# A change to a kernel

A Trainium2 kernel in Tile for eight cores. Each change is traced through the code before it is run; then its result is given, and at the end why.

## The reference

~~~python
import numpy as np
import jax
import jax.numpy as jnp
def _softmax(x, axis=-1):
    return jax.nn.softmax(x, axis=axis)
def _gelu(x):
    return jax.nn.gelu(x, approximate=True)
def _silu(x):
    return jax.nn.silu(x)
def _sigmoid(x):
    return jax.nn.sigmoid(x)
def _layernorm(x, axis=-1, eps=1e-05):
    m = jnp.mean(x, axis=axis, keepdims=True)
    v = jnp.var(x, axis=axis, keepdims=True)
    return (x - m) / jnp.sqrt(v + eps)
def _scatter_add(tgt, idx, src, axis=0):
    return tgt.at[idx].add(src)
def _segment_sum(src, seg, n):
    return jax.ops.segment_sum(src, seg, n)
kernel_name = 'mk_adaln_d1_jaxref_r4_969ac7'
def setup_float32(seed: int=0):
    np.random.seed(seed)
    _w = jnp.asarray
    def _L0_attn_setup():
        import jax, jax.numpy as jnp
        import numpy as np
        HIDDEN = 512
        NUM_HEADS = 16
        HEAD_DIM = HIDDEN // NUM_HEADS
        RANK = 64
        BATCH = 1
        SEQ = 512
        key = jax.random.key(0)
        k1, k2, k3, k4, k5 = jax.random.split(key, 5)
        s_in = 0.02
        return {'hidden_states': jax.random.normal(k1, (BATCH, SEQ, HIDDEN), jnp.float32), 'Wq': jax.random.normal(k2, (RANK, HIDDEN), jnp.float32) * s_in, 'Wk': jax.random.normal(k3, (RANK, HIDDEN), jnp.float32) * s_in, 'Wv': jax.random.normal(k4, (HIDDEN, HIDDEN), jnp.float32) * s_in, 'Wo': jax.random.normal(k5, (HIDDEN, HIDDEN), jnp.float32) * s_in}
    _L0_attn_in = _L0_attn_setup()
    def _L0_ffn_setup():
        import math
        import jax, jax.numpy as jnp
        import numpy as np
        DIM = 512
        RANK = 8
        B, T = (4, 1024)
        def _orthogonal(key, n):
            a = jax.random.normal(key, (n, n), dtype=jnp.float32)
            q, r = jnp.linalg.qr(a)
            q = q * jnp.sign(jnp.diagonal(r))[None, :]
            return q
        key = jax.random.key(0)
        kx, kf = jax.random.split(key)
        x = jax.random.normal(kx, (B, T, DIM), dtype=jnp.float32)
        fkeys = jax.random.split(kf, RANK)
        factors = jnp.stack([_orthogonal(fkeys[r], DIM) * (r + 1) ** (-0.5) for r in range(RANK)])
        bias = jnp.zeros((DIM,), dtype=jnp.float32)
        return {'x': x, 'factors': factors, 'bias': bias}
    _L0_ffn_in = _L0_ffn_setup()
    _L0_c = _w((lambda *s: np.random.randn(*s).astype(np.float32) * 0.05)(4, 512))
    _L0_wmod = _w((lambda *s: np.random.randn(*s).astype(np.float32) * 0.05)(512, 6 * 512) * 512 ** (-0.5))
    _d = {'L0_attn_hidden_states': _L0_attn_in['hidden_states'], 'L0_attn_Wq': _L0_attn_in['Wq'], 'L0_attn_Wk': _L0_attn_in['Wk'], 'L0_attn_Wv': _L0_attn_in['Wv'], 'L0_attn_Wo': _L0_attn_in['Wo'], 'L0_ffn_factors': _L0_ffn_in['factors'], 'L0_ffn_bias': _L0_ffn_in['bias'], 'L0_c': _L0_c, 'L0_wmod': _L0_wmod}
    _x0 = _d['L0_attn_hidden_states']
    _d['L0_attn_hidden_states'] = jax.random.normal(jax.random.fold_in(jax.random.key(0), 1), (4, 1024, 512), dtype=_x0.dtype)
    del _x0
    return _d
def reference_float32(L0_attn_hidden_states, L0_attn_Wq, L0_attn_Wk, L0_attn_Wv, L0_attn_Wo, L0_ffn_factors, L0_ffn_bias, L0_c, L0_wmod):
    def _L0_attn_ref(hidden_states, Wq, Wk, Wv, Wo):
        import jax, jax.numpy as jnp
        import numpy as np
        HIDDEN = 512
        NUM_HEADS = 16
        HEAD_DIM = HIDDEN // NUM_HEADS
        RANK = 64
        BATCH = 1
        SEQ = 512
        b, s, _ = hidden_states.shape
        qf = hidden_states @ Wq.T
        kf = hidden_states @ Wk.T
        head_f = jnp.ones((NUM_HEADS, RANK), hidden_states.dtype)
        scores = jnp.einsum('hr,bir,bjr->bhij', head_f, qf, kf)
        attn = jax.nn.softmax(scores.astype(jnp.float32), axis=-1).astype(hidden_states.dtype)
        v = (hidden_states @ Wv.T).reshape(b, s, NUM_HEADS, HEAD_DIM).transpose(0, 2, 1, 3)
        out = jnp.einsum('bhij,bhjd->bhid', attn, v)
        out = out.transpose(0, 2, 1, 3).reshape(b, s, HIDDEN)
        return out @ Wo.T
    def _L0_ffn_ref(x, factors, bias):
        import math
        import jax, jax.numpy as jnp
        import numpy as np
        DIM = 512
        RANK = 8
        B, T = (4, 1024)
        def _orthogonal(key, n):
            a = jax.random.normal(key, (n, n), dtype=jnp.float32)
            q, r = jnp.linalg.qr(a)
            q = q * jnp.sign(jnp.diagonal(r))[None, :]
            return q
        rank = factors.shape[0]
        mixed = jnp.einsum('btd,rde->bte', x, factors)
        mixed = mixed / math.sqrt(rank) + bias
        return mixed
    x = L0_attn_hidden_states
    mod = (_silu(L0_c) @ L0_wmod).reshape(L0_c.shape[0], 6, 1, -1)
    sa, ca, ga, sb, cb, gb = (mod[:, 0], mod[:, 1], mod[:, 2], mod[:, 3], mod[:, 4], mod[:, 5])
    ga = (2 * (ga >= 0) - 1) * jnp.maximum(jnp.abs(ga), 0.25)
    gb = (2 * (gb >= 0) - 1) * jnp.maximum(jnp.abs(gb), 0.25)
    h = _layernorm(x, axis=-1) * (1 + ca) + sa
    x = x + ga * _L0_attn_ref(h, L0_attn_Wq, L0_attn_Wk, L0_attn_Wv, L0_attn_Wo)
    h = _layernorm(x, axis=-1) * (1 + cb) + sb
    x = x + gb * _L0_ffn_ref(h, L0_ffn_factors, L0_ffn_bias)
    return x
_drawn_inputs = setup_float32
def setup_float32(seed=0):
    import zlib
    import numpy as np
    out = dict(_drawn_inputs(seed))
    spreads = {'L0_ffn_bias': (0.0, 0.877)}
    factors = {'L0_attn_Wq': 7.96, 'L0_attn_Wk': 7.449, 'L0_attn_Wv': 7.243, 'L0_attn_Wo': 7.234}
    for name, (base, spread) in spreads.items():
        noise = np.random.default_rng([zlib.crc32(name.encode()), seed]).standard_normal(out[name].shape)
        drawn = base * np.exp(spread * noise) if base else spread * noise
        out[name] = jnp.asarray(drawn.astype(out[name].dtype))
    for name, factor in factors.items():
        out[name] = (out[name] * factor).astype(out[name].dtype)
    return out
def setup_inputs():
    return {k: jnp.asarray(v).astype(jnp.bfloat16) for k, v in setup_float32(0).items()}
def reference(**inputs):
    out = reference_float32(**{k: v.astype(jnp.float32) for k, v in inputs.items()})
    return jax.tree.map(lambda v: v.astype(jnp.bfloat16), out)
~~~

## The kernel

This version passes the check below.

~~~python
from concourse import bass, mybir
from concourse.libnrt import (
    PhysicalAddress,
    get_dma_mask_from_physical,
    logical_to_physical_core_id,
)
from concourse.kernels.custom_comms.operand import DstId, remote_transfer
from concourse.masks import make_identity
F32 = mybir.dt.float32
BF16 = mybir.dt.bfloat16
F16 = mybir.dt.float16
ALU = mybir.AluOpType
ACTF = mybir.ActivationFunctionType
ET = mybir.EngineType
AX = mybir.AxisListType
P = 128
D = 512
EPS = 1e-5
MAX_SCALE = 64.0
def input_shard_spec():
    cores = ("core_a", "core_b", "hbm")
    return {
        "L0_attn_hidden_states": (("core_a", "core_b"), "hbm", None),
        "L0_attn_Wo": (("core_b", "hbm"), None),
        "L0_ffn_factors": (None, ("core_b", "hbm"), None),
        "L0_wmod": (None, cores),
    }
class Route:
    def __init__(self, arm):
        self.arm = arm
        self.rank = arm.logical % 8
        self.first = arm.logical - self.rank
    def phys(self, rank):
        return logical_to_physical_core_id(self.first + rank, self.arm.node_id_4)
    def mask(self, rank):
        return get_dma_mask_from_physical(self.arm.pa.phys, self.phys(rank))
    def mask_between(self, src, dst):
        return get_dma_mask_from_physical(self.phys(src), self.phys(dst))
    def dst(self, rank):
        pa = PhysicalAddress.from_phys(self.phys(rank))
        return DstId(rid=pa.rid, pnc=pa.pnc)
    def die_masks(self):
        first = self.rank - self.rank % 4
        taken, res = 0, {}
        for k in sorted(
            range(first, first + 4), key=lambda k: (bin(self.mask(k)).count("1"), k)
        ):
            free = self.mask(k) & ~taken
            mine = [e for e in range(16) if free >> e & 1][:4]
            assert len(mine) == 4
            res[k] = sum(1 << e for e in mine)
            taken |= res[k]
        return res
def split(mask, n):
    engines = [e for e in range(16) if mask >> e & 1]
    return [sum(1 << e for e in engines[k::n]) for k in range(n)]
def arms(tc, engines):
    for arm in tc.SwitchCoreId(engines, n=256):
        yield Route(arm)
def kernel(tc, ins, outs):
    nc = tc.nc
    with (
        tc.sbuf_pool(name="const", bufs=1) as cp,
        tc.sbuf_pool(name="work", bufs=2) as wp,
        tc.psum_pool(name="ps", bufs=1) as pp,
        tc.manual_schedule(
            engines={ET.PE, ET.Activation, ET.DVE, ET.Pool, ET.SP}
        ),
    ):
        build(tc, nc, ins, outs[0], cp, wp, pp)
def build(tc, nc, ins, out, cp, wp, pp):
    def ps(tag, shape, dt, name):
        return pp.tile(shape, dt, name=name, tag=tag)
    def sb(shape, dt, name):
        return cp.tile(shape, dt, name=name)
    c_sb = sb([4, D], BF16, "c_sb")
    x_sb = sb([P, 4, D], BF16, "x_sb")
    wm_sb = sb([P, 4, 384], BF16, "wm_sb")
    wqk_sb = sb([P, D], BF16, "wqk_sb")
    wo_sb = sb([P, D], BF16, "wo_sb")
    wv_sb = sb([P, 4, D], BF16, "wv_sb")
    f_sb = sb([P, 8, D], BF16, "f_sb")
    bias_sb = sb([P, D], BF16, "bias_sb")
    x_in = ins["L0_attn_hidden_states"]
    nc.scalar.dma_start(out=c_sb[:], in_=ins["L0_c"][:, :])
    nc.sync.dma_start(out=x_sb[:, 0, :], in_=x_in[0, 0:P, :])
    nc.sync.dma_start(
        out=wm_sb[:], in_=ins["L0_wmod"][:, :].rearrange("(t p) c -> p t c", p=P)
    )
    for t in range(1, 4):
        nc.sync.dma_start(out=x_sb[:, t, :], in_=x_in[0, t * P : (t + 1) * P, :])
    nc.sync.dma_start(out=wqk_sb[0:64, :], in_=ins["L0_attn_Wq"][:, :])
    nc.sync.dma_start(out=wqk_sb[64:128, :], in_=ins["L0_attn_Wk"][:, :])
    nc.sync.dma_start(out=wo_sb[:], in_=ins["L0_attn_Wo"][:, :])
    for h in range(2):
        nc.sync.dma_start(
            out=wv_sb[:, :, h * 256 : (h + 1) * 256],
            in_=ins["L0_attn_Wv"][:, h * 256 : (h + 1) * 256].rearrange("(t p) d -> p t d", p=P),
        )
    id_b = sb([P, P], BF16, "id_b")
    id_h = sb([P, P], F16, "id_h")
    ones_row = sb([1, P], F16, "ones_row")
    ones_col = sb([P, 1], BF16, "ones_col")
    mhalf = sb([P, 4], F32, "mhalf")
    wake = sb([1, 1], F32, "wake")
    make_identity(nc, id_b[:])
    nc.vector.memset(wake[:], 0.0)
    nc.vector.memset(ones_row[:], 1.0)
    nc.vector.memset(ones_col[:], 1.0)
    nc.vector.memset(mhalf[:], -0.5)
    nc.scalar.activation(wake[:], wake[:], ACTF.Exp)
    nc.vector.tensor_copy(id_h[:], id_b[:])
    zeros = sb([P, D], BF16, "zeros")
    nc.vector.memset(zeros[:], 0.0)
    def spin(n):
        idle_ps = ps("x", [P, D], F32, "idle_ps")
        for _ in range(n):
            nc.tensor.matmul(idle_ps[:], lhsT=id_b[:], rhs=zeros[:], start=True, stop=True)
    def load_factors(lo, hi):
        nc.vector.memset(f_sb[0:1, lo:hi, 0:1], 0.0)
        for g in range(lo, hi, 2):
            nc.sync.dma_start(
                out=f_sb[:, g : g + 2, :],
                in_=ins["L0_ffn_factors"][g : g + 2, :, :].rearrange("r d e -> d r e"),
            )
    mrow = sb([1, 3072], F16, "mrow")
    grow = sb([8, 384], BF16, "grow")
    wvo = sb([P, 4, 4, P], BF16, "wvo")
    fsum = sb([P, 4, D], BF16, "fsum")
    ka = [sb([65, D], F16, f"ka{h}") for h in range(2)]
    vp = [sb([P, 4, D], BF16, f"vp{h}") for h in range(2)]
    recv = sb([P, 8, 4, D], BF16, "recv")
    qa = sb([65, D], F16, "qa")
    kb = sb([P, D], F16, "kb")
    q2 = sb([P, D], F16, "q2")
    for h in range(2):
        nc.vector.memset(ka[h][64:65, :], MAX_SCALE)
    shared = [mrow, grow, wvo, fsum, ka[1], kb, vp[1], recv]
    with tc.collective(
        replica_groups=[list(range(8))], shared_outs=[s[:] for s in shared], sems=20
    ) as cc:
        s_mod, s_g, s_f, s_k = cc.sems[0:4]
        s_wvo = cc.sems[4], cc.sems[19]
        s_v = cc.sems[5:8]
        s_o = cc.sems[8:18]
        s_l = cc.sems[18]
        spin(3)
        ct_ps = ps("r", [P, 4, 4], BF16, "ct_ps")
        for t in range(4):
            nc.tensor.transpose(
                ct_ps[:, t, :], c_sb[:, t * P : (t + 1) * P], id_b[0:4, 0:4]
            )
        ce = sb([P, 4, 4], F32, "ce")
        sct = sb([P, 4, 4, 2], BF16, "sct")
        nc.scalar.activation(ce[:], ct_ps[:], ACTF.Exp, scale=-1.0)
        st = sb([P, 4, 6], F32, "st")
        ag = sb([P, 4, 2], F32, "ag")
        rstd = sb([P, 4], F32, "rstd")
        ve = sb([P, 4], F32, "ve")
        xn = sb([P, 4, D], F16, "xn")
        ht = sb([P, 4, D], F16, "ht")
        tps = {}
        def stats(t):
            nc.vector.bn_stats(st[:, t, :], x_sb[:, t, :])
            nc.vector.bn_aggr(ag[:, t, :], st[:, t, :])
        def rsq(sl):
            nc.vector.tensor_scalar_add(ve[:, sl], ag[:, sl, 1], EPS)
            nc.gpsimd.tensor_tensor(
                out=rstd[:, sl], in0=ve[:, sl], in1=mhalf[:, sl], op=ALU.pow
            )
        def norm(t):
            nc.vector.tensor_scalar(
                out=xn[:, t, :], in0=x_sb[:, t, :], scalar1=ag[:, t, 0:1],
                scalar2=rstd[:, t : t + 1], op0=ALU.subtract, op1=ALU.mult,
            )
        def xpose(t):
            h = t // 2
            for n in range(2):
                if (h, n) not in tps:
                    tps[h, n] = ps("oxsy"[2 * h + n], [P, 2, 2, P], F16, f"tp{h}{n}")
            for dt in range(4):
                nc.tensor.transpose(
                    tps[h, dt % 2][:, dt // 2, t % 2, :], xn[:, t, dt * P : (dt + 1) * P], id_h[:]
                )
        stats(0)
        nc.vector.tensor_scalar_add(ce[:], ce[:], 1.0)
        nc.vector.reciprocal(ce[:], ce[:])
        for k in range(2):
            nc.vector.tensor_tensor(out=sct[:, :, :, k], in0=ct_ps[:], in1=ce[:], op=ALU.mult)
        spin(2)
        m_ps = ps("y", [8, 384], F32, "m_ps")
        for t in range(4):
            nc.tensor.matmul(
                m_ps[:], lhsT=sct[:, t, :, :].rearrange("p b k -> p (b k)"),
                rhs=wm_sb[:, t, :], start=t == 0, stop=t == 3,
            )
        spin(2)
        nc.vector.bn_stats(st[:, 1, :], x_sb[:, 1, :])
        nc.vector.bn_stats(st[:, 2, :], x_sb[:, 2, :])
        nc.vector.bn_aggr(ag[:, 1, :], st[:, 1, :])
        rsq(slice(0, 2))
        load_factors(0, 4)
        nc.vector.bn_stats(st[:, 3, :], x_sb[:, 3, :])
        nc.vector.bn_aggr(ag[:, 2, :], st[:, 2, :])
        mv = sb([8, 384], F16, "mv")
        mg = sb([8, 384], BF16, "mg")
        nc.scalar.copy(mv[:], m_ps[:])
        nc.scalar.copy(mg[:], m_ps[:])
        for src, dst, sem, to in (
            (mv, mrow, s_mod, "R S c -> S () (R c)"), (mg, grow, s_g, "R S c -> S R c")
        ):
            inc = cc.remote_dma_broadcast_einops(
                dst[:], src[:], remote_sem=sem, rearrange=to
            )
            cc.wait_inc(sem, inc, acquire=[dst[:]])
        nc.vector.bn_aggr(ag[:, 3, :], st[:, 3, :])
        rsq(slice(2, 4))
        wot = sb([P, 4, P], BF16, "wot")
        wot_ps = ps("s", [P, 4, P], BF16, "wot_ps")
        for ft in range(4):
            nc.tensor.transpose(wot_ps[:, ft, :], wo_sb[:, ft * P : (ft + 1) * P], id_b[:])
        nc.scalar.copy(wot[:], wot_ps[:])
        wqkt = sb([P, 4, P], BF16, "wqkt")
        wq_ps = ps("r", [P, 4, P], BF16, "wq_ps")
        for t in range(4):
            nc.tensor.transpose(wq_ps[:, t, :], wqk_sb[:, t * P : (t + 1) * P], id_b[:])
        nc.scalar.copy(wqkt[:], wq_ps[:])
        norm(0)
        norm(1)
        def send(pairs, local=None):
            for rt in arms(tc, [ET.Pool]):
                for to, src, dsts, sem in pairs:
                    if to == "die":
                        masks = rt.die_masks().items()
                    else:
                        peer = rt.rank ^ 1
                        masks = [(peer, m) for m in split(rt.mask(peer), len(dsts))]
                        assert sum(bin(m).count("1") for _, m in masks) == 16
                    cc.remote_dma_fused(
                        [
                            remote_transfer(
                                dst_ids=[rt.dst(k)], dma_engine_mask=m, remote_sem=sem.sem,
                                src=src, dst=dsts[n % len(dsts)](rt),
                            )
                            for n, (k, m) in enumerate(masks)
                        ],
                        local_sem=local,
                    )
        wvo_my = sb([P, 4, P], BF16, "wvo_my")
        def fuse(h, tag):
            w_ps = ps(tag, [P, 2, P], F32, f"wvo_ps{h}")
            for k in range(2):
                dt = h * 2 + k
                for ft in range(4):
                    nc.tensor.matmul(
                        w_ps[:, k, :], lhsT=wv_sb[:, ft, dt * P : (dt + 1) * P],
                        rhs=wot[:, ft, :], start=ft == 0, stop=ft == 3,
                    )
            dts = slice(h * 2, h * 2 + 2)
            nc.scalar.copy(wvo_my[:, dts, :], w_ps[:])
            send([("die", wvo_my[:, dts, :], [lambda rt: wvo[:, rt.rank % 4, dts, :]], s_wvo[h])], s_l)
            cc.wait_inc(s_wvo[h], 16, acquire=[wvo[:, :, dts, :]])
        one = ones_row[0:1, 0:1]
        mc_ps = ps("r", [P, 4, 4], F32, "mc_ps")
        def columns(k, ch, row, unit):
            for t in range(4):
                o = ch * D + t * P
                nc.tensor.matmul(
                    mc_ps[:, k, t : t + 1], lhsT=row[0:1, o : o + P], rhs=unit,
                    start=True, stop=True,
                )
        fuse(0, "y")
        xpose(0)
        load_factors(4, 8)
        norm(2)
        norm(3)
        xpose(1)
        fuse(1, "t")
        columns(0, 1, mrow, one)
        columns(1, 0, mrow, one)
        xpose(2)
        xpose(3)
        gs = sb([8, 384], BF16, "gs")
        ga = sb([8, 384], BF16, "ga")
        nc.vector.tensor_scalar(
            out=gs[:], in0=grow[:], scalar1=0.0, scalar2=-0.5, op0=ALU.is_ge, op1=ALU.add
        )
        nc.gpsimd.tensor_tensor(out=ga[:], in0=grow[:], in1=gs[:], op=ALU.mult)
        mcol = sb([P, 4, 4], F32, "mcol")
        nc.vector.tensor_scalar_add(mcol[:, 0, :], mc_ps[:, 0, :], 1.0)
        nc.vector.tensor_copy(mcol[:, 1, :], mc_ps[:, 1, :])
        def mod(dt, h):
            nc.vector.tensor_scalar(
                out=ht[:, dt, h * 256 : (h + 1) * 256], in0=tps[h, dt % 2][:, dt // 2, :, :],
                scalar1=mcol[:, 0, dt : dt + 1], scalar2=mcol[:, 1, dt : dt + 1],
                op0=ALU.mult, op1=ALU.add,
            )
        def mod_act(dt, h):
            nc.scalar.activation(
                ht[:, dt, h * 256 : (h + 1) * 256], tps[h, dt % 2][:, dt // 2, :, :],
                ACTF.Identity, bias=mcol[:, 1, dt : dt + 1], scale=mcol[:, 0, dt : dt + 1],
            )
        qk_ps = [ps(tag, [P, 256], F32, f"qk_ps{tag}") for tag in ("t", "o")]
        def queries(h, dts):
            for n, dt in enumerate(dts):
                nc.tensor.matmul(
                    qk_ps[h][:], lhsT=wqkt[:, dt, :], rhs=ht[:, dt, h * 256 : (h + 1) * 256],
                    start=n == 0, stop=n == 3,
                )
        mod(0, 0)
        mod_act(1, 0)
        mod(2, 0)
        mod_act(3, 0)
        nc.vector.tensor_scalar(
            out=ga[:], in0=ga[:], scalar1=0.125, scalar2=4.0, op0=ALU.max, op1=ALU.mult
        )
        nc.vector.tensor_tensor(out=ga[:], in0=ga[:], in1=gs[:], op=ALU.mult)
        mod_act(1, 1)
        mod(0, 1)
        mod_act(3, 1)
        mod(2, 1)
        queries(0, (0, 1, 2, 3))
        columns(2, 4, mrow, one)
        columns(3, 3, mrow, one)
        queries(1, (1, 0, 3, 2))
        g_bc = [sb([P, D], BF16, f"g_bc{k}") for k in range(2)]
        def evac(eng, dst, lo, h, to=0):
            o, a = dst[to : to + 64, h * 256 : (h + 1) * 256], qk_ps[h][lo : lo + 64, :]
            if eng is nc.scalar:
                eng.copy(o, a)
            else:
                eng.tensor_copy(o, a)
        def gate_rows(k, ch):
            first = ch * D // 384
            cut = 384 * (first + 1) - ch * D
            nc.sync.dma_start(
                out=g_bc[k][:, 0:cut],
                in_=ga[first : first + 1, 384 - cut :].unsqueeze(1).to_broadcast([1, P, cut]),
            )
            nc.sync.dma_start(
                out=g_bc[k][:, cut:],
                in_=ga[first + 1 : first + 2, 0 : D - cut].unsqueeze(1).to_broadcast([1, P, D - cut]),
            )
        gate_rows(0, 2)
        f_my = sb([P, D], BF16, "f_my")
        f4 = sb([P, 4, D], F16, "f4")
        f2 = sb([P, 2, D], F16, "f2")
        def add(out_ap, a, b, eng=nc.vector):
            eng.tensor_tensor(out=out_ap, in0=a, in1=b, op=ALU.add)
        add(f4[:, 0, :], f_sb[:, 0, :], f_sb[:, 2, :], nc.gpsimd)
        add(f4[:, 1, :], f_sb[:, 1, :], f_sb[:, 3, :], nc.gpsimd)
        evac(nc.scalar, ka[0], 64, 0)
        evac(nc.vector, ka[0], 64, 1)
        evac(nc.scalar, qa, 0, 0)
        evac(nc.scalar, q2, 0, 0, 64)
        send(
            [
                (
                    "peer", ka[0][0:64, :],
                    [lambda rt: ka[1][0:64, :], lambda rt: kb[64:128, :]], s_k,
                ),
            ]
        )
        cc.wait_inc(s_k, 16, acquire=[ka[1][0:64, :], kb[64:128, :]])
        gate_rows(1, 5)
        nc.vector.memset(bias_sb[0:1, 0:1], 0.0)
        nc.sync.dma_start(
            out=bias_sb[:], in_=ins["L0_ffn_bias"][:].unsqueeze(0).to_broadcast([P, D])
        )
        evac(nc.scalar, qa, 0, 1)
        evac(nc.scalar, q2, 0, 1, 64)
        cbsb = sb([P, 4, P], F16, "cbsb")
        def cb_rows():
            nc.gpsimd.tensor_scalar(
                out=cbsb[:, :, 0:64], in0=mcol[:, 2, :].unsqueeze(2).to_broadcast([P, 4, 64]),
                scalar1=1.0 / D, scalar2=None, op0=ALU.mult,
            )
            nc.gpsimd.tensor_copy(
                cbsb[:, :, 64:128], mcol[:, 3, :].unsqueeze(2).to_broadcast([P, 4, 64])
            )
        add(f4[:, 2:4, :], f4[:, 0:2, :], f_sb[:, 4:6, :])
        for k, plus in ((2, 1.0), (3, 0.0)):
            nc.vector.tensor_scalar(
                out=mcol[:, k, :], in0=mc_ps[:, k, :], scalar1=plus, scalar2=8.0 ** -0.5,
                op0=ALU.add, op1=ALU.mult,
            )
        v_t = {}
        def project(t, dts=range(4)):
            if t not in v_t:
                v_t[t] = ps("xyor"[t], [P, 4, P], F32, f"v_ps{t}")
            for dt in dts:
                nc.tensor.matmul(
                    v_t[t][:], lhsT=ht[:, dt, t * P : (t + 1) * P], rhs=wvo[:, :, dt, :],
                    start=dt == 0, stop=dt == 3,
                )
        def values(t):
            if t not in v_t:
                project(t)
            nc.vector.tensor_tensor(
                out=vp[0][:, t, :], in0=v_t[t][:].rearrange("p a b -> p (a b)"), in1=g_bc[0][:],
                op=ALU.mult,
            )
        def send_values(lo, hi, sem):
            send([("peer", vp[0][:, lo:hi, :], [lambda rt: vp[1][:, lo:hi, :]], sem)], s_l)
            cc.wait_inc(sem, 16, acquire=[vp[1][:, lo:hi, :]])
        s_t = {}
        nms, pts, o_t, r_t, x2s, x2bs, rs2s, h2s = {}, {}, {}, {}, {}, {}, {}, {}
        def scores(i):
            s_ps = ps("sttt"[i], [P, 2, D], F32, f"s_ps{i}")
            for h, (q, k, rows) in enumerate(
                ((qa, ka[0], slice(0, 64)), (q2, kb, slice(64, 128)))
            ):
                nc.tensor.matmul(
                    s_ps[:, h, :], lhsT=q[rows, i * P : (i + 1) * P], rhs=k[rows, :],
                    start=True, stop=True,
                )
            s_t[i] = s_ps
        def row_max(i):
            nm = nms[i] = wp.tile([P, 1], BF16, name="nm")
            nc.vector.tensor_reduce(
                out=nm[:], in_=s_t[i][:], axis=AX.XY, op=ALU.max, negate=True
            )
        def shift(i):
            rows = ps("toox"[i], [P, P], F32, f"shift_ps{i}")
            nc.tensor.matmul(
                rows[:], lhsT=nms[i][:].to_broadcast([P, P]), rhs=id_b[:], start=True, stop=True
            )
            nc.scalar.mul(qa[64:65, i * P : (i + 1) * P], rows[0:1, :], 1.0 / MAX_SCALE)
        t_t, rinvs = {}, {}
        def probs(i, jts=range(8), tag="s"):
            if i not in pts:
                pts[i] = wp.tile([P, 8, P], BF16, name="pt")
            t_ps = ps(tag, [P, len(jts), P], F32, f"t_ps{i}_{jts[0]}")
            t_t.update({(i, jt): (t_ps, k) for k, jt in enumerate(jts)})
            for k, jt in enumerate(jts):
                nc.tensor.matmul(
                    t_ps[:, k, :], lhsT=ka[jt // 4][:, (jt % 4) * P : (jt % 4 + 1) * P],
                    rhs=qa[:, i * P : (i + 1) * P], start=True, stop=True,
                )
        def exps(i, jts=range(8)):
            lo, hi = jts[0], jts[-1] + 1
            t_ps, k = t_t[i, lo]
            nc.scalar.activation(
                pts[i][:, lo:hi, :], t_ps[:, k : k + hi - lo, :], ACTF.Exp
            )
        sums = {}
        def row_sum(i):
            e = wp.tile([P, 2, D], BF16, name="e")
            sums[i] = wp.tile([P, 1], F32, name="rsum")[:]
            nc.scalar.activation(
                e[:], s_t[i][:], ACTF.Exp, bias=nms[i][:], accum_out=sums[i]
            )
        def row_sum_pe(i):
            r_ps = ps("yox"[i], [P, 1], F32, f"r_ps{i}")
            for jt in range(8):
                nc.tensor.matmul(
                    r_ps[:], lhsT=pts[i][:, jt, :], rhs=ones_col[:], start=jt == 0, stop=jt == 7
                )
            sums[i] = r_ps[:]
        def row_inv(i):
            rinvs[i] = wp.tile([P, 1], F32, name="rinv")
            nc.vector.reciprocal(rinvs[i][:], sums[i])
        def attend(i, jts, cols=None):
            if (i, cols) not in o_t:
                tag = "oy"[cols] if i == 2 else "rs"[cols] if i == 3 else "xr"[i]
                o_t[i, cols] = ps(tag, [P, D], F32, f"o_ps{i}_{cols}")
            sl = slice(0, D) if cols is None else slice(cols * 256, cols * 256 + 256)
            for jt in jts:
                nc.tensor.matmul(
                    o_t[i, cols][:, sl], lhsT=pts[i][:, jt, :], rhs=vp[jt // 4][:, jt % 4, sl],
                    start=jt == 0, stop=jt == 7,
                )
        def resid(i, cols=None):
            sl = slice(0, D) if cols is None else slice(cols * 256, cols * 256 + 256)
            if i not in x2s:
                x2s[i] = wp.tile([P, D], F16, name="x2", bufs=3)
            nc.vector.scalar_tensor_tensor(
                out=x2s[i][:, sl], in0=o_t[i, cols][:, sl], scalar=rinvs[i][:],
                in1=x_sb[:, i, sl], op0=ALU.mult, op1=ALU.add,
            )
        st2s, ag2s = {}, {}
        def half_stats(i, h):
            if i not in st2s:
                st2s[i] = wp.tile([P, 2, 6], F32, name="st2")
            nc.vector.bn_stats(st2s[i][:, h, :], x2s[i][:, h * 256 : (h + 1) * 256])
        def full_stats(i):
            st2s[i] = wp.tile([P, 1, 6], F32, name="st1")
            nc.vector.bn_stats(st2s[i][:, 0, :], x2s[i][:])
        def add_eps(i):
            nc.vector.tensor_scalar_add(st2s[i][:, 0, 2:3], st2s[i][:, 0, 2:3], D * EPS)
        def aggregate(i):
            ag2s[i] = wp.tile([P, 2], F32, name="ag2")
            nc.vector.bn_aggr(ag2s[i][:], st2s[i][:])
        def inv_std(i):
            rs2s[i] = wp.tile([P, 1], F32, name="rs2")
            nc.gpsimd.tensor_tensor(
                out=rs2s[i][:], in0=ag2s[i][:, 1:2], in1=mhalf[:, 0:1], op=ALU.pow
            )
        def rest(i, cols=slice(0, D)):
            if i not in x2bs:
                x2bs[i] = wp.tile([P, D], F32, name="x2b", bufs=3)
            nc.gpsimd.tensor_tensor(
                out=x2bs[i][:, cols], in0=x2s[i][:, cols], in1=b1_bc[:, cols], op=ALU.add
            )
        t2s = {}
        def turn(i, dts=range(4), tag="x"):
            t2 = ps(tag, [P, 4, P], F16, f"t2_{i}_{dts[0]}")
            if i not in h2s:
                h2s[i] = wp.tile([P, 4, P], F16, name="h2")
            lo, hi = dts[0], dts[-1] + 1
            for dt in dts:
                nc.tensor.transpose(t2[:, dt, :], x2s[i][:, dt * P : (dt + 1) * P], id_h[:])
            t2s[i, lo] = t2
        def copy_turned(i, dts=range(4)):
            lo, hi = dts[0], dts[-1] + 1
            nc.scalar.copy(h2s[i][:, lo:hi, :], t2s[i, lo][:, lo:hi, :])
        outr = out[:, :, :].rearrange("b (h t p) d -> (b h) t p d", h=2, t=4)
        def mix(i, y, dts, cols=slice(0, D)):
            for dt in dts:
                nc.tensor.matmul(
                    y[:, cols], lhsT=h2s[i][:, dt, :], rhs=fc[:, dt, cols],
                    start=dt == 0, stop=dt == 3,
                )
        def finish(i, y, cols=slice(0, D)):
            nc.vector.scalar_tensor_tensor(
                out=recv[:, 0, i, cols], in0=y[:, cols], scalar=rs2s[i][:],
                in1=x2bs[i][:, cols], op0=ALU.mult, op1=ALU.add,
            )
        def gather(i, parts, local=None, after=None):
            for rt in arms(tc, [ET.Pool]):
                for cols, sems in parts if rt.rank else ():
                    sem = sems[rt.rank // 4 if len(sems) == 2 else 0]
                    cc.remote_dma_fused(
                        [
                            remote_transfer(
                                dst_ids=[rt.dst(0)], dma_engine_mask=rt.mask(0),
                                remote_sem=sem.sem, src=recv[:, 0, i, cols],
                                dst=recv[:, rt.rank, i, cols],
                            )
                        ],
                        local_sem=local,
                    )
                if after:
                    sem, many, srcs = after
                    n = 16 * many
                    if rt.rank:
                        srcs = srcs + [recv[:, 0, 2, :]]
                        n += bin(rt.mask(0)).count("1")
                    cc.wait_inc(sem, n, acquire_for_writing=srcs, block_collective=True)
        def store(pieces):
            for rt in arms(tc, [ET.Pool, ET.SP]):
                for i, cols, sem, lo, hi in () if rt.rank else pieces:
                    first = max(lo, 1)
                    n = sum(bin(rt.mask_between(s, 0)).count("1") for s in range(first, hi))
                    if n:
                        cc.wait_inc(sem, n, acquire=[recv[:, first:hi, i, cols]])
                    nc.sync.dma_start(
                        out=outr[lo:hi, i, :, cols].rearrange("r p d -> p r d"),
                        in_=recv[:, lo:hi, i, cols],
                    )
        full, left, right = slice(0, D), slice(0, 256), slice(256, D)
        fs = sb([P, 4, D], BF16, "fs")
        fg = sb([P, 4, D], BF16, "fg")
        fc = sb([P, 4, D], BF16, "fc")
        cm = sb([P, D], BF16, "cm")
        bb = sb([P, D], F32, "bb")
        bg = sb([P, D], F32, "bg")
        b1_bc = sb([P, D], F32, "b1_bc")
        def gain(t):
            eng = nc.gpsimd if t == 3 else nc.vector
            eng.tensor_scalar(
                out=fs[:, t, :], in0=fg[:, t, :], scalar1=mcol[:, 2, t : t + 1],
                scalar2=None, op0=ALU.mult,
            )
        def centre(t):
            nc.vector.tensor_tensor(
                out=fc[:, t : t + 2, :], in0=fs[:, t : t + 2, :],
                in1=cm[:].unsqueeze(1).to_broadcast([P, 2, D]), op=ALU.subtract,
            )
        for dts in ((0,), (1,)):
            project(0, dts)
            project(1, dts)
        project(0, (2,))
        scores(0)
        row_max(0)
        add(f2[:], f4[:, 2:4, :], f_sb[:, 6:8, :])
        add(f_my[:], f2[:, 0, :], f2[:, 1, :], nc.gpsimd)
        send([("die", f_my[:], [lambda rt: fsum[:, rt.rank % 4, :]], s_f)], s_l)
        cc.wait_inc(s_f, 16, acquire=[fsum[:]])
        cb_rows()
        project(1, (2,))
        project(0, (3,))
        project(1, (3,))
        values(0)
        project(2, (0, 1, 2))
        shift(0)
        project(2, (3,))
        project(3, (0, 1))
        probs(0)
        for jts in (range(4), range(4, 8)):
            exps(0, jts)
        values(1)
        send_values(0, 2, s_v[0])
        scores(1)
        project(3, (2, 3))
        values(2)
        send_values(2, 3, s_v[1])
        row_max(1)
        attend(0, (0, 1, 2))
        nc.gpsimd.tensor_tensor(out=bg[:], in0=bias_sb[:], in1=g_bc[1][:], op=ALU.mult)
        values(3)
        send_values(3, 4, s_v[2])
        row_sum_pe(0)
        row_inv(0)
        nc.vector.tensor_tensor(
            out=fg[:], in0=fsum[:], in1=g_bc[1][:].unsqueeze(1).to_broadcast([P, 4, D]),
            op=ALU.mult,
        )
        attend(0, (4, 5))
        shift(1)
        attend(0, (6, 3))
        probs(1)
        exps(1)
        scores(2)
        for t in (3, 0, 1, 2):
            gain(t)
        row_max(2)
        cm_ps = ps("y", [P, D], F32, "cm_ps")
        for t in range(4):
            nc.tensor.matmul(
                cm_ps[:], lhsT=cbsb[:, t, :], rhs=fg[:, t, :], start=t == 0, stop=t == 3
            )
        nc.scalar.copy(bb[0:64, :], cm_ps[64:128, :])
        nc.scalar.copy(bb[64:128, :], cm_ps[64:128, :])
        attend(0, (7,))
        resid(0)
        nc.gpsimd.tensor_tensor(out=b1_bc[:], in0=bb[:], in1=bg[:], op=ALU.add)
        attend(1, range(3))
        shift(2)
        nc.scalar.copy(cm[0:64, :], cm_ps[0:64, :])
        nc.scalar.copy(cm[64:128, :], cm_ps[0:64, :])
        attend(1, (3,))
        probs(2)
        turn(0)
        copy_turned(0)
        attend(1, range(4, 8))
        row_sum_pe(1)
        exps(2)
        full_stats(0)
        add_eps(0)
        aggregate(0)
        rest(0)
        inv_std(0)
        centre(0)
        centre(2)
        y_0 = ps("y", [P, D], F32, "y_0")
        mix(0, y_0, range(4))
        row_inv(1)
        resid(1)
        finish(0, y_0)
        gather(0, [(full, s_o[0:2])])
        scores(3)
        row_sum_pe(2)
        full_stats(1)
        row_inv(2)
        rest(1)
        attend(2, range(2), 0)
        turn(1, tag="r")
        copy_turned(1)
        add_eps(1)
        aggregate(1)
        inv_std(1)
        attend(2, range(2, 8), 0)
        row_max(3)
        resid(2, 0)
        rest(2, left)
        y_1 = ps("r", [P, D], F32, "y_1")
        mix(1, y_1, range(4))
        attend(2, range(3), 1)
        shift(3)
        finish(1, y_1)
        gather(1, [(full, s_o[2:4])])
        store(
            [
                (0, full, None, 0, 1), (0, full, s_o[0], 1, 4), (0, full, s_o[1], 4, 8),
                (1, full, None, 0, 1),
            ]
        )
        attend(2, range(3, 8), 1)
        turn(2, range(0, 2), "x")
        copy_turned(2, range(0, 2))
        resid(2, 1)
        rest(2, right)
        half_stats(2, 0)
        probs(3, range(4))
        exps(3, range(4))
        probs(3, range(4, 8), "o")
        turn(2, range(2, 4), "y")
        copy_turned(2, range(2, 4))
        exps(3, range(4, 8))
        half_stats(2, 1)
        add_eps(2)
        aggregate(2)
        inv_std(2)
        row_sum(3)
        y_2 = ps("x", [P, D], F32, "y_2")
        mix(2, y_2, range(4))
        attend(3, range(8), 0)
        finish(2, y_2)
        row_inv(3)
        resid(3, 0)
        gather(2, [(full, s_o[4:6])], s_l)
        store([(1, full, s_o[2], 1, 4), (1, full, s_o[3], 4, 8), (2, full, None, 0, 1)])
        rest(3, left)
        attend(3, range(8), 1)
        turn(3, range(0, 2))
        copy_turned(3, range(0, 2))
        half_stats(3, 0)
        resid(3, 1)
        rest(3, right)
        add_eps(3)
        half_stats(3, 1)
        aggregate(3)
        inv_std(3)
        y_l = ps("t", [P, D], F32, "y_l")
        y_r = ps("o", [P, D], F32, "y_r")
        turn(3, range(2, 4), "r")
        copy_turned(3, range(2, 4))
        mix(3, y_l[:], range(0, 2), left)
        mix(3, y_r[:], range(0, 2), right)
        mix(3, y_l[:], range(2, 4), left)
        mix(3, y_r[:], range(2, 4), right)
        finish(3, y_l[:], left)
        finish(3, y_r[:], right)
        gather(
            3, [(left, s_o[6:8]), (right, s_o[8:10])], after=(s_l, 6, [wvo_my[:], f_my[:], vp[0][:]])
        )
        store(
            [
                (2, full, s_o[4], 1, 4), (2, full, s_o[5], 4, 8), (3, full, None, 0, 1),
                (3, left, s_o[6], 1, 4), (3, left, s_o[7], 4, 8),
                (3, right, s_o[8], 1, 4), (3, right, s_o[9], 4, 8),
            ]
        )
~~~

## The check

Each version is built for the chip and then run in the instruction-level simulator with its race detector on. The run must end, and the outputs must be finite and agree with the reference within bounds. A version can fail by a data race, a semaphore race, a deadlock, NaN or inf, wrong values, a read of memory that it has not written, or a refusal by the build. The simulator fills memory that was never written with NaN and refuses most reads of bytes that still belong to an earlier tile. Tile gives a tile its slot at its first write; tiles of one tag take their slots in the order in which the code first writes them, while other ready work may be reordered; a deadlock over slots is found when the kernel is built.

## Change 1, to the kernel above

~~~diff
--- before.py
+++ after.py
@@ -175,12 +175,17 @@
             )
         def xpose(t):
             h = t // 2
-            for n in range(2):
-                if (h, n) not in tps:
-                    tps[h, n] = ps("oxsy"[2 * h + n], [P, 2, 2, P], F16, f"tp{h}{n}")
+            if t % 2 == 0:
+                if h == 0:
+                    tp = [ps(k, [P, 2, 2, P], F16, f"tp{k}") for k in "ox"]
+                    where = (tp[0], 0), (tp[1], 0), (tp[0], 1), (tp[1], 1)
+                else:
+                    tp = [ps("s", [P, 4, 2, P], F16, "tps"), ps("y", [P, 1, 2, P], F16, "tpy")]
+                    where = (tp[0], 0), (tp[1], 0), (tp[0], 1), (tp[0], 2)
+                tps.update({(h, dt): tile[:, k, :, :] for dt, (tile, k) in enumerate(where)})
             for dt in range(4):
                 nc.tensor.transpose(
-                    tps[h, dt % 2][:, dt // 2, t % 2, :], xn[:, t, dt * P : (dt + 1) * P], id_h[:]
+                    tps[h, dt][:, t % 2, :], xn[:, t, dt * P : (dt + 1) * P], id_h[:]
                 )
         stats(0)
         nc.vector.tensor_scalar_add(ce[:], ce[:], 1.0)
@@ -270,12 +275,12 @@
                     start=True, stop=True,
                 )
         fuse(0, "y")
-        xpose(0)
         load_factors(4, 8)
         norm(2)
         norm(3)
+        fuse(1, "t")
+        xpose(0)
         xpose(1)
-        fuse(1, "t")
         columns(0, 1, mrow, one)
         columns(1, 0, mrow, one)
         xpose(2)
@@ -285,19 +290,19 @@
         nc.vector.tensor_scalar(
             out=gs[:], in0=grow[:], scalar1=0.0, scalar2=-0.5, op0=ALU.is_ge, op1=ALU.add
         )
-        nc.gpsimd.tensor_tensor(out=ga[:], in0=grow[:], in1=gs[:], op=ALU.mult)
+        nc.vector.tensor_tensor(out=ga[:], in0=grow[:], in1=gs[:], op=ALU.mult)
         mcol = sb([P, 4, 4], F32, "mcol")
         nc.vector.tensor_scalar_add(mcol[:, 0, :], mc_ps[:, 0, :], 1.0)
         nc.vector.tensor_copy(mcol[:, 1, :], mc_ps[:, 1, :])
         def mod(dt, h):
             nc.vector.tensor_scalar(
-                out=ht[:, dt, h * 256 : (h + 1) * 256], in0=tps[h, dt % 2][:, dt // 2, :, :],
+                out=ht[:, dt, h * 256 : (h + 1) * 256], in0=tps[h, dt],
                 scalar1=mcol[:, 0, dt : dt + 1], scalar2=mcol[:, 1, dt : dt + 1],
                 op0=ALU.mult, op1=ALU.add,
             )
         def mod_act(dt, h):
             nc.scalar.activation(
-                ht[:, dt, h * 256 : (h + 1) * 256], tps[h, dt % 2][:, dt // 2, :, :],
+                ht[:, dt, h * 256 : (h + 1) * 256], tps[h, dt],
                 ACTF.Identity, bias=mcol[:, 1, dt : dt + 1], scale=mcol[:, 0, dt : dt + 1],
             )
         qk_ps = [ps(tag, [P, 256], F32, f"qk_ps{tag}") for tag in ("t", "o")]
@@ -311,18 +316,17 @@
         mod_act(1, 0)
         mod(2, 0)
         mod_act(3, 0)
+        mod_act(1, 1)
+        mod(0, 1)
+        mod(2, 1)
+        mod(3, 1)
         nc.vector.tensor_scalar(
             out=ga[:], in0=ga[:], scalar1=0.125, scalar2=4.0, op0=ALU.max, op1=ALU.mult
         )
-        nc.vector.tensor_tensor(out=ga[:], in0=ga[:], in1=gs[:], op=ALU.mult)
-        mod_act(1, 1)
-        mod(0, 1)
-        mod_act(3, 1)
-        mod(2, 1)
         queries(0, (0, 1, 2, 3))
         columns(2, 4, mrow, one)
         columns(3, 3, mrow, one)
-        queries(1, (1, 0, 3, 2))
+        queries(1, (0, 1, 2, 3))
         g_bc = [sb([P, D], BF16, f"g_bc{k}") for k in range(2)]
         def evac(eng, dst, lo, h, to=0):
             o, a = dst[to : to + 64, h * 256 : (h + 1) * 256], qk_ps[h][lo : lo + 64, :]
@@ -341,7 +345,6 @@
                 out=g_bc[k][:, cut:],
                 in_=ga[first + 1 : first + 2, 0 : D - cut].unsqueeze(1).to_broadcast([1, P, D - cut]),
             )
-        gate_rows(0, 2)
         f_my = sb([P, D], BF16, "f_my")
         f4 = sb([P, 4, D], F16, "f4")
         f2 = sb([P, 2, D], F16, "f2")
@@ -351,6 +354,8 @@
         add(f4[:, 1, :], f_sb[:, 1, :], f_sb[:, 3, :], nc.gpsimd)
         evac(nc.scalar, ka[0], 64, 0)
         evac(nc.vector, ka[0], 64, 1)
+        nc.vector.tensor_tensor(out=ga[:], in0=ga[:], in1=gs[:], op=ALU.mult)
+        gate_rows(0, 2)
         evac(nc.scalar, qa, 0, 0)
         evac(nc.scalar, q2, 0, 0, 64)
         send(
~~~

### Trace

1. The diff, in order.
 - `xpose`: half 0 keeps two [P,2,2,P] F16 tiles on tags o and x. Half 1 becomes [P,4,2,P] on tag s and [P,1,2,P] on tag y. `tps` is now keyed by (h, dt) and holds access patterns.
 - `fuse(1, "t")` moves ahead of `xpose(0)`, and `xpose(0)` moves after `norm(3)`.
 - `ga = grow * gs` moves from Pool to DVE.
 - `mod` and `mod_act` read `tps[h, dt]`.
 - Half 1 is reordered; dt 3 moves from ACT to DVE. The clamp of `ga` follows the mods.
 - `queries(1, ...)` takes order 0, 1, 2, 3.
 - The last `ga` multiply and `gate_rows(0, 2)` move after the two key evacuations.

2. Tile sizes and indices. Tag s: 4·2·128·2 = 2048 bytes, exactly one bank, in a slot that `s_ps0` and the [P,8,P] F32 `t_ps` (4096 bytes) already size. Tag y: 512 bytes. Tags o and x: 1024 bytes each. Slots are sized to the largest tile of a tag, so PSUM does not grow: s and t take 2 banks each, and x, y, o, r take 1 each, 8 in all.

3. Does every `tps` entry exist, and is each written before it is read? t=0 gives h=0 and fills (0,0)=o[0], (0,1)=x[0], (0,2)=o[1], (0,3)=x[1]. t=1 reuses them with index `t % 2` = 1. t=2 fills (1,0)=s[0], (1,1)=y[0], (1,2)=s[1], (1,3)=s[2]; t=3 writes the second column block. Each entry is [P,2,P]; `tps[h, dt][:, t % 2, :]` is [P,128], matching the F16 transpose input and `id_h`. `mod` reads [P,2,P] into 256 columns, both blocks written. s[3] is neither written nor read. Slicing an access pattern taken before a first write also occurs at `sums[i] = wp.tile(...)[:]`, and `mix` slices `y_l[:]` again. No unwritten byte is read.

4. Do six transposes in bank s disturb one another? The Trainium skill's PSUM page says a 2-byte transpose writes pairs as 4-byte words, never accumulates, and places elements correctly for unit-step even runs starting on 4-byte boundaries. Each block is 128 elements, 256 bytes, at offsets such as 0, 256, 512 and 1024. The clearing of written bits leaves data alone, so earlier blocks keep their values. Nothing accumulates there.

5. Bank conflicts between readers. Can ACT and DVE read one bank together? Tag o holds (0,0) and (0,2): `mod`, DVE. Tag x holds (0,1) and (0,3): `mod_act`, ACT. Tag s holds (1,0), (1,2), (1,3): `mod(0,1)`, `mod(2,1)`, `mod(3,1)`, all DVE. Tag y holds (1,1): `mod_act(1,1)`, ACT. Each bank has one reader engine. Writer against reader is a tracked dependency on the same tile. The move of dt 3 to DVE agrees with its move to bank s.

6. Slot order with one buffer per tag, for a cycle.
 - o: `tpo`, then `qk_ps[1]`. First write is `queries(1)`, needing `mod(0,0)` and `mod(2,0)` on DVE, which need `xpose(0)` and `xpose(1)`, both earlier on PE.
 - x: idle tile (PE only), `tpx`, later `v_ps0`, which needs ACT's `mod_act(1,0)` and `mod_act(3,0)`.
 - y: `m_ps`, `wvo_ps0`, `tpy`, `v_ps1`. `tpy` needs the ACT copy of `wvo_ps0`, early on ACT. `v_ps1` needs `mod_act(1,1)`.
 - s: `wot_ps`, `tps`, `s_ps0`. The last needs three DVE mods.
 - t: `wvo_ps1`, `qk_ps[0]`; needs the ACT copy from `fuse(1)`.
 - r: `wq_ps`, `mc_ps`; unchanged.
 All edges point backwards in code order, so no cycle closes.

7. Queue order under the manual schedule. PE runs fuse 0, fuse 1, xposes 0 and 1, columns 0 and 1, xposes 2 and 3, queries 0, columns 2 and 3, queries 1. DVE runs norm 2, norm 3, `gs`, `ga`, `mcol`, then mods. ACT runs both fuse copies, mods (1,0), (3,0), (1,1), then evacuations. `xpose(0)` now sits behind the norms in code, but `norm(2)` and `norm(3)` need only `rstd` from Pool, which depends on no transpose of `xpose`. `fuse(1)` needs `wv_sb` and `wot`, both produced before. Pool still meets send 0, wait 0, send 1, wait 1 in that order; `wvo_my` and `wvo` use disjoint `dts` slices, and `s_wvo[0]` and `s_wvo[1]` are separate semaphores expecting 16 each. Counts unchanged.

8. `ga` on DVE: who brings in `grow`? `cc.wait_inc(sem, inc, acquire=[dst[:]])` precedes it, and `gs` on DVE already read `grow`. Dropping the Pool read takes no wait away, since the acquire stands by itself. Both SBUF inputs start at partition 0, same quadrant, so the VectorE two-input hang rule does not fire. BF16 elementwise multiply is legal there. The consecutive DVE reads after writes of `gs` and `ga` need a semaphore, as the VectorE page warns; Tile generates these.

9. Is `ga` complete at each `gate_rows`? The sequence is `ga = grow*gs`, clamp `max 0.125, mult 4`, then `ga*gs`, then `gate_rows(0, 2)`, then `gate_rows(1, 5)`. For g = 0.1: 0.05, 0.125, 0.5, 0.25, matching the reference; for g = -0.6: 0.3, 1.2, -0.6. Had the DMA preceded the final multiply, the sign would be lost, but the diff places it after. `g_bc[0]` is first read in `values(0)`, later; the SP queue ahead of it holds only loads.
 The multiply waits behind `evac(nc.vector, ka[0], 64, 1)`, which needs `queries(1)`. `queries(1)` does not need `ga`. This costs time only.

10. `queries(1, (0,1,2,3))`: start at n=0, stop at n=3, over four `ht` blocks. Half 1 has (1,1) on ACT and (0,1), (2,1), (3,1) on DVE; half 0 keeps all four. Every column of `ht` is written once. Between start and stop no other matmul enters bank o; `columns(2)` and `columns(3)` land in r and finish earlier.

11. Weighing. The riskiest new access is dt 3 of half 1, now at s[2] beside DVE-read blocks; it closes at `where = (tp[0], 0), (tp[1], 0), (tp[0], 1), (tp[0], 2)` with `mod(3, 1)` on the same engine. The next is the delayed `ga`, closed by `gate_rows(0, 2)` following the final multiply. No fault is met, so a pass is forecast, with small doubt left for unseen builder behaviour.

Verdict before the run: it passes the check (chance of passing: 90 in 100).

### Result

The version passed the check.

## Why change 1 passed

A near version gave wrong values:

~~~text
AssertionError: relative error 2.056641e+00 > 2e-2
assert 2.0566409030285886 < 0.02
~~~

From that version to this one:

~~~diff
--- before.py
+++ after.py
@@ -346,5 +346,4 @@
                 in_=ga[first + 1 : first + 2, 0 : D - cut].unsqueeze(1).to_broadcast([1, P, D - cut]),
             )
-        gate_rows(0, 2)
         f_my = sb([P, D], BF16, "f_my")
         f4 = sb([P, 4, D], F16, "f4")
@@ -357,4 +356,5 @@
         evac(nc.vector, ka[0], 64, 1)
         nc.vector.tensor_tensor(out=ga[:], in0=ga[:], in1=gs[:], op=ALU.mult)
+        gate_rows(0, 2)
         evac(nc.scalar, qa, 0, 0)
         evac(nc.scalar, q2, 0, 0, 64)
~~~

The order most easily broken is the gate's. `ga` is built in place: `grow` times `gs` (plus or minus 0.5) gives half the magnitude, the clamp line with `scalar1=0.125, scalar2=4.0` gives max(2|g|, 0.5), and the last multiply by `gs` halves that and restores the sign. Change 1 moves this last multiply below `evac(nc.vector, ka[0], 64, 1)`, and `gate_rows(0, 2)` moves with it, directly below.

In the near version `gate_rows(0, 2)` still stood after its definition, ahead of the multiply. Tile follows dependencies in the order of the code, so that DMA took the clamped values: positive and twice the gate. For g = -0.6 it broadcast 1.2 instead of -0.6. `values` multiplies `g_bc[0]` into `vp[0]`, which also goes to the peer, so the attention term is wrong on both. Nothing races: the later multiply simply waits for the read. The message gives only relative error 2.056641 against 2e-2; since the two versions differ only in that call's place, the cause is pinned. `gate_rows(1, 5)` follows the multiply in both.

The repacked transposes hold too: the half-1 tile on tag s has only DVE readers, the one on tag y only ACT, and every `(h, dt)` entry is written before its mod. The rule, program order deciding which value is read, is Tile's, and the near run agrees with it.

On a chip. No chip run of this version is shown, and a pass in the simulator leaves that open.

The trace in hindsight. Step 9 decided it: it ran the three stages of `ga` by hand and placed the DMA after the last one. Its remark that the sign would be lost describes the near version's fault, though there the magnitude doubles as well.

Step 7 is false in "Pool still meets send 0, wait 0, send 1, wait 1": these `cc.wait_inc` calls run nothing on Pool, and later accesses of the `wvo` slices wait for the 16. This does not change the verdict. The pass settles that the build finds no slot cycle and accepts the saved access patterns.

To carry over. When a step of a buffer updated in place is moved, check that every DMA reading that buffer still stands after the last update in the code; a dependency tracker orders the read faithfully but on whichever value the code order gives.
